# A change to a kernel

A Trainium2 kernel in raw Bass. Each change is traced through the code before it is run; then its result is given, and at the end why.

## The inputs

From the reference program:

~~~python
kernel_name = 'mk_metaformer_d1_conv_nchw256_r4_e2d788'
_drawn_inputs = setup_inputs
def setup_inputs(seed: int=0):
    np.random.seed(seed)
    _w = jnp.asarray
    def _rec_inputs():
        import jax
        import jax.numpy as jnp
        _gk = jax.random.key(seed)
        x = -0.000125 + 0.9999 * jax.random.normal(jax.random.fold_in(_gk, 1), (32, 64, 16, 16), jnp.float32)
        return x
    x = _rec_inputs()
    def _L0_conv_setup():
        import jax, jax.numpy as jnp
        import numpy as np
        _E2M1_GRID = np.array([0.0, 0.5, 1.0, 1.5, 2.0, 3.0, 4.0, 6.0], dtype=np.float32)
        _E2M1_MIDS = np.array([0.25, 0.75, 1.25, 1.75, 2.5, 3.5, 5.0], dtype=np.float32)
        _BLOCK = 16
        def fake_quant_nvfp4(t):
            shape = t.shape
            v = t.reshape(-1, _BLOCK)
            amax = jnp.max(jnp.abs(v), axis=-1, keepdims=True)
            exp = jnp.ceil(jnp.log2(jnp.maximum(amax, jnp.float32(1e-30)) / 6.0))
            scale = jnp.where(amax > 0, jnp.exp2(exp), jnp.float32(1.0))
            u = v / scale
            a = jnp.abs(u)
            grid = jnp.asarray(_E2M1_GRID, dtype=t.dtype)
            mids = jnp.asarray(_E2M1_MIDS, dtype=t.dtype)
            idx = jnp.digitize(a, mids)
            q = jnp.sign(u) * grid[idx]
            return (q * scale).reshape(shape)
        key = jax.random.key(seed)
        kx, kw = jax.random.split(key)
        x = jax.random.normal(kx, (32, 64, 16, 16), dtype=jnp.float32)
        w = jax.random.normal(kw, (64, 64, 3, 3), dtype=jnp.float32) * 0.05
        return {'x': x, 'w': w}
    _L0_conv_all = _L0_conv_setup()
    _L0_conv_in = {k: v for k, v in _L0_conv_all.items() if k in ('w',)}
    del _L0_conv_all
    def _L0_ffn_setup():
        import jax, jax.numpy as jnp
        import numpy as np
        B, T, D, H, E = (16, 1024, 64, 128, 8)
        key = jax.random.key(seed)
        ks = jax.random.split(key, 5)
        x = jax.random.normal(ks[0], (B, T, D), dtype=jnp.float32)
        gate_w = jax.random.normal(ks[1], (D, E), dtype=jnp.float32) * 0.02
        gate_b = jnp.zeros((E,), dtype=jnp.float32)
        W1 = jax.random.normal(ks[2], (E, D, H), dtype=jnp.float32) * 0.02
        b1 = jnp.zeros((E, H), dtype=jnp.float32)
        W2 = jax.random.normal(ks[3], (E, H, D), dtype=jnp.float32) * 0.02
        b2 = jnp.zeros((E, D), dtype=jnp.float32)
        return {'x': x, 'gate_w': gate_w, 'gate_b': gate_b, 'W1': W1, 'b1': b1, 'W2': W2, 'b2': b2}
    _L0_ffn_all = _L0_ffn_setup()
    _L0_ffn_in = {k: v for k, v in _L0_ffn_all.items() if k in ('gate_w', 'gate_b', 'W1', 'b1', 'W2', 'b2')}
    del _L0_ffn_all
    return {'x': x, 'L0_conv_w': _L0_conv_in['w'], 'L0_ffn_gate_w': _L0_ffn_in['gate_w'], 'L0_ffn_gate_b': _L0_ffn_in['gate_b'], 'L0_ffn_W1': _L0_ffn_in['W1'], 'L0_ffn_b1': _L0_ffn_in['b1'], 'L0_ffn_W2': _L0_ffn_in['W2'], 'L0_ffn_b2': _L0_ffn_in['b2']}
def setup_inputs(seed=0):
    import zlib
    import numpy as np
    out = dict(_drawn_inputs(seed))
    spreads = {'L0_ffn_gate_b': (0.0, 0.666), 'L0_ffn_b1': (0.0, 0.8), 'L0_ffn_b2': (0.0, 0.592)}
    factors = {'L0_ffn_gate_w': 5.115, 'L0_ffn_W1': 8.0, 'L0_ffn_W2': 8.0}
    for name, (base, spread) in spreads.items():
        noise = np.random.default_rng([zlib.crc32(name.encode()), seed]).standard_normal(out[name].shape)
        drawn = base * np.exp(spread * noise) if base else spread * noise
        out[name] = jnp.asarray(drawn.astype(out[name].dtype))
    for name, factor in factors.items():
        out[name] = (out[name] * factor).astype(out[name].dtype)
    return out
~~~

## The kernel

This version passes the check below. Parts that the changes do not touch are left out, as marked.

~~~python
import concourse.bass as bass
from concourse import mybir
from contextlib import ExitStack
IMAGES, CH, SIDE = 32, 64, 16
PIX = SIDE * SIDE
EXPERTS, HIDDEN = 8, 128
TAPS = 9
PAIRS = IMAGES // 2
NCH = 8
COLS = PAIRS * PIX
W = COLS // NCH
TILES = W // 128
GROUPS = 2 * TILES
CTOK = GROUPS * 128
BLK = 16
PAD = SIDE + 2
HALF_IN = CH // 2
# ... lines 18 to 25 stand in the diff
SIGN_BIT = -0x80000000
ABS_MASK = 0x7FFFFFFF
MAGIC = 1.5 * 2.0 ** 22
ONE_BITS_2 = 0x7F000000
BELOW_4_3 = 1.33333325386047363281
AMAX_FLOOR = 1e-30
WSCALE = 2.0 ** 13
E2M1_MIDS = (5.0, 3.5, 2.5, 1.75, 1.25, 0.75, 0.25)
def program(nc, x, conv_w, gate_w, gate_b, W1, b1, W2, b2, out):
    fp32, fp16, bf16 = mybir.dt.float32, mybir.dt.float16, mybir.dt.bfloat16
    i32, u32 = mybir.dt.int32, mybir.dt.uint32
    ALU, ACT, AX = mybir.AluOpType, mybir.ActivationFunctionType, mybir.AxisListType
    ds = bass.ds
    x_d = x.rearrange("(q r) c h w -> (r c) q (h w)", r=2)
    out_d = out.rearrange("(q r) c h w -> (r c) q (h w)", r=2)
# ... lines 41 to 46 stand in the diff
        def sb(name, shape, dt=fp32):
            return ctx.enter_context(nc.sbuf_tensor(name, shape, dt))
        def sem(name):
            return ctx.enter_context(nc.semaphore(name))
# ... lines 51 to 57 stand in the diff
        xT = sb("xT", [128, NCH * CTOK], fp16)
        ssum = sb("ssum", [128, NCH, GROUPS])
# ... lines 60 to 70 left out
        sel2 = sb("sel2", [128, GROUPS, EXPERTS])
        sel = sb("sel", [128, GROUPS, EXPERTS])
# ... lines 73 to 82 stand in the diff
        stack_id = sb("stack_id", [128, CH], bf16)
        iota_i = sb("iota_i", [128, GROUPS, EXPERTS], i32)
        iota_e = sb("iota_e", [128, GROUPS, EXPERTS])
        eps1 = sb("eps1", [128, 1])
# ... lines 87 to 93 stand in the diff
        w_amax = sb("w_amax", [128, EXPERTS + 1])
        w_gmax = sb("w_gmax", [128, EXPERTS + 1])
        w_pow = sb("w_pow", [128, EXPERTS + 1])
# ... lines 97 to 105 stand in the diff
        CWN = HALF_IN * TAPS
        cw_u, cw_a, cw_n, cw_m = (scratch[:, 2 * NW + k * CWN:2 * NW + (k + 1) * CWN] for k in range(4))
        cw_steps = scratch[:, 2 * NW + 4 * CWN:2 * NW + 11 * CWN].rearrange("p (k n) -> p k n", k=7)
        BLKS = W // BLK
        amax, bscale = (scratch[:, (6 + k) * NW:(6 + k) * NW + NCH * BLKS].rearrange("p (c b) -> p c b", c=NCH)
# ... lines 111 to 114 left out
        cw_scale = sb("cw_scale", [128, WBLK])
# ... lines 116 to 128 stand in the diff
        border_zero = sem("border_zero")
        w_amax_ready = sem("w_amax_ready")
        w_gmax_ready = sem("w_gmax_ready")
        w_inv_ready = sem("w_inv_ready")
# ... lines 133 to 138 left out
        cw_level_ready = sem("cw_level_ready")
# ... lines 140 to 147 stand in the diff
        ss1 = sem("ss1")
        std1 = sem("std1")
# ... lines 150 to 155 stand in the diff
        exponent_ready = sem("exponent_ready")
        magic_ready = sem("magic_ready")
# ... lines 158 to 164 stand in the diff
        std2 = sem("std2")
        rstd2 = sem("rstd2")
        xn2_ready = sem("xn2_ready")
        xh_ready = sem("xh_ready")
# ... lines 169 to 172 left out
        z_ready = sem("z_ready")
        exp_ready = sem("exp_ready")
# ... lines 175 to 190 stand in the diff
            held = []
            for k, (_, v) in enumerate(waits):
                if not isinstance(v, int):
                    if (eng.engine, k) not in turn:
                        turn[eng.engine, k] = eng.alloc_register(f"count{k}")
                    eng.reg_mov(turn[eng.engine, k], v)
                    v = turn[eng.engine, k]
                held.append(v)
            eng.wait_ge(const_ready, 5)
            for (s, _), v in zip(waits, held):
                eng.wait_ge(s, v)
        def bank(b, n=W):
            return ps[:, ds(b * W, n)]
# ... lines 204 to 206 left out
        def _(sp):
# ... lines 208 to 240 stand in the diff
            def link(ins):
                count[0] += 1
                ins.then_inc(pool_link, 1)
                pool.wait_ge(pool_link, count[0])
# ... lines 245 to 250 left out
            pool.affine_select(out=center[:, :], in_=center[:, :], fill=1.0 - 1.0 / CH, **diag).then_inc(const_ready, 1)
            pool.affine_select(out=identf[:, :], in_=identf[:, :], fill=1.0, **diag).then_inc(const_ready, 1)
# ... lines 253 to 256 left out
            pool.affine_select(out=stack_id[:, :], in_=stack_id[:, :], fill=1.0, compare_op=ALU.not_equal,
                               base=-CH, pattern=[[-1, CH]], channel_multiplier=1).then_inc(const_ready, 1)
            pool.memset(eps1[:, :], LN1_EPS)
            pool.memset(eps2[:, :], LN2_EPS)
            link(pool.iota(iota_i[:, :, :], pattern=[[0, GROUPS], [1, EXPERTS]], base=0, channel_multiplier=0))
# ... lines 262 to 267 stand in the diff
            link(last)
            pool.wait_ge(w_amax_ready, 1)
            pool.partition_all_reduce(w_gmax[:, :], w_amax[:, :], 128, bass.bass_isa.ReduceOp.max).then_inc(w_gmax_ready, 1)
            link(pool.tensor_tensor(cw_steps[:, 0:3, :], cw_steps[:, 0:3, :], cw_steps[:, 3:6, :], ALU.add))
# ... lines 272 to 278 stand in the diff
                               w_inv[:, 0:EXPERTS].unsqueeze(2).to_broadcast([128, EXPERTS, HIDDEN]), ALU.mult)
            pool.tensor_tensor(w_sc[:, NW:NW + EXPERTS], w_raw[:, NW:NW + EXPERTS],
# ... lines 281 to 319 stand in the diff
            def deviation(c, summed, eps, ready):
                act.wait_ge(summed, c + 1)
                act.activation(std[:, ds(c, 1), :], ssum[:, ds(c, 1), :], ACT.Sqrt, bias=eps[:, 0:1],
                               scale=1.0 / CH).then_inc(ready, 1)
# ... lines 324 to 326 left out
            with act.Fori(1, NCH) as c:
# ... lines 328 to 337 stand in the diff
                lanes = slice(r * CH, (r + 1) * CH)
# ... lines 339 to 344 stand in the diff
                               xn[:, ds(c * W, W)].rearrange("p (t r c) -> p t r c", r=2, c=CH), ACT.Copy).then_inc(xh_ready, 1)
            def take_xT(c):
                act.wait_ge(hlT_ready, c + 1)
                act.activation(xT[:, ds(c * CTOK, CTOK)], ps[:, :].bitcast(fp16)[:, ds(c * CTOK, CTOK)], ACT.Copy).then_inc(xT_ready, 1)
            def exponential(c):
                act.wait_ge(z_ready, c + 1)
                act.activation(ex[:, ds(c, 1), :, :], ex[:, ds(c, 1), :, :], ACT.Exp).then_inc(exp_ready, 1)
            for step in range(NCH + 6):
# ... lines 353 to 358 left out
                if 0 <= step - 5 < NCH:
# ... lines 360 to 385 stand in the diff
            base = [0]
            def link(ins, stand=False):
                count[0] += 1
                ins.then_inc(dve_link, 1)
                if stand:
# ... lines 391 to 403 stand in the diff
            link(dve.tensor_reduce(cw_max[:, :], blocks(cw), AX.X, ALU.max, apply_absolute_value=True))
            link(dve.tensor_scalar(cw_max[:, :], cw_max[:, :], AMAX_FLOOR, BELOW_4_3, ALU.max, ALU.mult))
# ... lines 406 to 408 left out
            link(dve.tensor_scalar(cw_inv[:, :], cw_inv[:, :], 4.0, None, ALU.mult))
            link(dve.tensor_tensor(blocks(cw_u), blocks(cw), wide(cw_inv), ALU.mult))
# ... lines 411 to 423 stand in the diff
                dve.wait_ge(squared, c + 1)
                dve.tensor_reduce(ssum[:, ds(c, 1), :].rearrange("p z g -> p (z g)"),
                                  by_group(work[:, ds(c * W, W)]), AX.X, ALU.add).then_inc(summed, 1)
            def invert(c, deviations, inverted):
                dve.wait_ge(deviations, c + 1)
                dve.reciprocal(rstd[:, ds(c, 1), :], std[:, ds(c, 1), :]).then_inc(inverted, 1)
            def normalise(c, inverted, ready):
                dve.wait_ge(inverted, c + 1)
                dve.tensor_tensor(by_group(xn[:, ds(c * W, W)]), by_group(bank(c)), wide_groups(rstd, c),
                                  ALU.mult).then_inc(ready, 1)
            def layernorm(squared, summed, deviations, inverted, ready):
                reduce_squares(0, squared, summed)
# ... lines 436 to 455 stand in the diff
            dve.wait_ge(cwx_zero, 1)
            for half in range(2):
                lanes = slice(half * CH, (half + 1) * CH)
                for r in range(2):
# ... lines 460 to 471 stand in the diff
                dve.tensor_scalar(amax[:, ds(c, 1), :], amax[:, ds(c, 1), :], AMAX_FLOOR, BELOW_4_3 * 2.0 ** 20,
                                  ALU.max, ALU.mult).then_inc(block_bound, 1)
            def block_magics(c):
                dve.wait_ge(block_bound, c + 1)
                dve.tensor_scalar(bscale[:, ds(c, 1), :].bitcast(i32), amax[:, ds(c, 1), :].bitcast(i32), EXP_MASK, MANT_TOP,
                                  ALU.bitwise_and, ALU.bitwise_or).then_inc(block_magic, 1)
            def magics(c):
                dve.wait_ge(block_magic, c + 1)
                dve.wait_ge(exponent_ready, c + 1)
                m = blk(xn[:, ds(c * W, W)])
                dve.scalar_tensor_tensor(m, m, MAGIC, bscale[:, ds(c, 1), :].rearrange("p z b -> p (z b)").unsqueeze(2).to_broadcast([128, BLKS, BLK]),
# ... lines 483 to 489 stand in the diff
            block_magics(0)
# ... lines 491 to 501 left out
            bias(NCH - 2)
# ... lines 503 to 512 stand in the diff
                dve.wait_ge(logits_done, c + 1)
                l = logit[:, ds(c, 1), :, :].rearrange("p z g e -> p (z g) e")
# ... lines 515 to 519 left out
                dve.tensor_tensor(ex[:, ds(c, 1), :, :].rearrange("p z g e -> p (z g) e"), l,
                                  m.unsqueeze(2).to_broadcast([128, GROUPS, EXPERTS]), ALU.subtract).then_inc(z_ready, 1)
            for c in range(3):
                shifted_logits(c)
            def route_copy(c):
                link(dve.tensor_copy(lcur[:, :, :], logit[:, ds(c, 1), :, :].rearrange("p z g e -> p (z g) e")), stand=True)
            def route_max(groups):
                for g in groups:
                    last = dve.max(top[:, g, :], lcur[:, g, :])
                link(last, stand=True)
            def route_index(groups):
                for g in groups:
                    last = dve.max_index(topi[:, g, :], top[:, g, :], lcur[:, g, :])
                link(last)
# ... lines 534 to 536 left out
            def route_sum(c):
                dve.wait_ge(exp_ready, c + 1)
                dve.tensor_reduce(esum[:, :], ex_of(c), AX.X, ALU.add)
            def route_select():
                dve.tensor_tensor(sel1[:, :, :], iota_e[:, :, :], wide_e(topi[:, :, 0:1]), ALU.is_equal)
                link(dve.tensor_tensor(sel2[:, :, :], iota_e[:, :, :], wide_e(topi[:, :, 1:2]), ALU.is_equal))
            def route_gates(c):
                dve.reciprocal(rsum[:, :], esum[:, :])
                link(dve.tensor_tensor(sel[:, :, :], sel1[:, :, :], sel2[:, :, :], ALU.add))
                link(dve.tensor_tensor(picked[:, :, :], ex_of(c), sel[:, :, :], ALU.mult))
                if not (isinstance(c, int) and c == 0):
# ... lines 548 to 584 stand in the diff
            route_index(range(GROUPS))
            shifted_logits(4)
            route_sum(0)
            route_select()
# ... lines 589 to 607 stand in the diff
            def center_chunk(c, src, done):
                for t in range(TILES):
                    col = c * W + t * 128
                    last = pe.matmul(ps[:, col:col + 128], src[:, col:col + 128], center[:, :], start=True, stop=True)
                last.then_inc(done, 1)
# ... lines 613 to 615 left out
            for c in range(NCH):
                if c == NCH - 2:
                    pe.wait_ge(xn1_ready, NCH)
                    pe.wait_ge(cwx_ready, 1)
                    for k in range(TAPS):
                        last = pe.matmul(ps[:, CWT + k * CH:CWT + (k + 1) * CH],
# ... lines 622 to 631 stand in the diff
                    last = pe.transpose(ps[:, col:col + 128], xn[:, col:col + 128], identf[:, :])
                last.then_inc(xnT_ready, 1)
            with pe.Fori(0, NCH) as c:
                pe.wait_ge(q_ready, c + 1)
                for k in range(TAPS):
                    last = pe.matmul(bank(c), cw_bd[:, k, :, :].rearrange("p r o -> p (r o)"),
                                     qpad[:, ds(2 * c, 2), k // 3:k // 3 + SIDE, k % 3:k % 3 + SIDE],
# ... lines 639 to 645 stand in the diff
                for g in range(GROUPS):
                    col = c * CTOK + g * 128
                    last = pe.transpose(ps[:, :].bitcast(fp16)[:, col:col + 128],
                                        hl[:, c, g, :, :].rearrange("p z c -> p (z c)"), identh[:, :])
                last.then_inc(hlT_ready, 1)
            def logits(c):
# ... lines 652 to 657 left out
                last.then_inc(logits_done, 1)
# ... lines 659 to 662 left out
                    logits(c - 2)
# ... lines 664 to 721 stand in the diff
    import numpy as np
# ... lines 723 to 735 left out
~~~

## The check

Each version is built for the chip and then run in the instruction-level simulator with its race detector on. The run must end, and the outputs must be finite and agree with the reference within bounds. A version can fail by a data race, a semaphore race, a deadlock, NaN or inf, wrong values, a read of memory that it has not written, or a refusal by the build. The simulator fills memory that was never written with NaN and refuses most reads of bytes that still belong to an earlier tile.

## Change 1, to the kernel above

~~~diff
--- before.py
+++ after.py
@@ -18,8 +18,7 @@
 WBLK = HALF_IN * TAPS // BLK
 LN1_EPS, LN2_EPS = 1e-6, 1e-5
 UNITS = EXPERTS
-P_RING = 4
-H_PAIR = [0, 1, 2, 0, 1, 2, 0, 1]
+H_RING = 4
 G2_LAG = 2
 EXP_MASK = 0x7F800000
 MANT_TOP = 0x00400000
@@ -41,6 +40,7 @@
     cw_d = conv_w.rearrange("o (f i) a b -> f o (i a b)", f=2)
     W1_d = W1.rearrange("e d h -> d e h")
     W2_d = W2.rearrange("e h d -> h e d")
+    rows = nc.dram_tensor("gate_rows", [NCH, EXPERTS * GROUPS, 128], mybir.dt.float32, kind="Internal").ap()
     row_of = lambda v: v.rearrange("(a n) -> a n", a=1)
     ctx = ExitStack()
     with ctx:
@@ -51,7 +51,7 @@
         x_sb = sb("x_sb", [128, COLS])
         x2 = sb("x2", [128, COLS])
         work = sb("work", [128, COLS])
-        p_sb = work[:, :].rearrange("p (k n) -> p k n", k=P_RING)
+        h_sb = work[:, :].rearrange("p (k n) -> p k n", k=H_RING)
         xn = sb("xn", [128, COLS])
         qpad = sb("qpad", [128, PAIRS, PAD, PAD], bf16)
         hl = sb("hl", [128, NCH, GROUPS, 2, CH], fp16)
@@ -73,10 +73,8 @@
         picked = sb("picked", [128, GROUPS, EXPERTS])
         gate = sb("gate", [128, EXPERTS, GROUPS])
         gateT = sb("gateT", [EXPERTS * GROUPS, 128])
-        gate8 = sb("gate8", [128, CTOK])
-        grow = sb("grow", [1, EXPERTS * CTOK])
-        gbc = sb("gbc", [128, EXPERTS, CTOK])
-        o_sb = sb("o_sb", [128, 2, W])
+        gbc = sb("gbc", [128, 2, EXPERTS, W])
+        y_sb = sb("y_sb", [128, H_RING, W])
         center = sb("center", [128, 128])
         identf = sb("identf", [128, 128])
         identh = sb("identh", [128, 128], fp16)
@@ -87,7 +85,7 @@
         eps2 = sb("eps2", [128, 1])
         NW = EXPERTS * HIDDEN
         w_raw = sb("w_raw", [128, NW + EXPERTS])
-        scratch = gbc[:, :, :].rearrange("p e n -> p (e n)")
+        scratch = gbc[:, :, :, :].rearrange("p s e n -> p (s e n)")
         w_sc = scratch[:, 0:NW + EXPERTS]
         w_hi = sb("w_hi", [128, NW + EXPERTS], fp16)
         w_lo = sb("w_lo", [128, NW + EXPERTS], fp16)
@@ -97,9 +95,9 @@
         w_inv = sb("w_inv", [128, EXPERTS + 1])
         w_back = sb("w_back", [128, EXPERTS + 1])
         w2_sb = sb("w2_sb", [128, EXPERTS, CH])
-        b1_raw = sb("b1_raw", [EXPERTS, HIDDEN])
-        b1_sb = sb("b1_sb", [128, EXPERTS])
-        b2_sb = sb("b2_sb", [128, CH])
+        bias_raw = sb("bias_raw", [EXPERTS, HIDDEN + 2 * CH])
+        bias_sb = sb("bias_sb", [128, 2 * EXPERTS])
+        b1_sb, b2_sb = bias_sb[:, 0:EXPERTS], bias_sb[:, EXPERTS:2 * EXPERTS]
         gb_row = sb("gb_row", [1, EXPERTS])
         gb_sb = sb("gb_sb", [128, EXPERTS])
         cw = sb("cw", [128, HALF_IN * TAPS])
@@ -116,13 +114,12 @@
         cw_x = sb("cw_x", [128, TAPS, 2, 2, HALF_IN], bf16)
         cw_bd = sb("cw_bd", [128, TAPS, 2, CH], bf16)
         ps = ctx.enter_context(nc.psum_tensor("ps", [128, 8 * W], fp32))
-        ACC, SPARE = 6, 7
+        Y, SPARE = 4, 6
         CWT = (NCH - 2) * W
-        B1T = NCH * W - 128
+        BT = NCH * W - 128
         x_in = [sem(f"x_in{c}") for c in range(NCH)]
         w_in = sem("w_in")
         cw_in = sem("cw_in")
-        w2_in = sem("w2_in")
         b_in = sem("b_in")
         const_ready = sem("const_ready")
         pool_link = sem("pool_link")
@@ -140,8 +137,8 @@
         cwx_ready = sem("cwx_ready")
         cwT_ready = sem("cwT_ready")
         cwbd_ready = sem("cwbd_ready")
-        b1T_ready = sem("b1T_ready")
-        b1_ready = sem("b1_ready")
+        bT_ready = sem("bT_ready")
+        bias_ready = sem("bias_ready")
         dve_link = sem("dve_link")
         cent1 = sem("cent1")
         sq1 = sem("sq1")
@@ -150,6 +147,7 @@
         rstd1 = sem("rstd1")
         xn1_ready = sem("xn1_ready")
         xnT_ready = sem("xnT_ready")
+        v_ready = sem("v_ready")
         block_max = sem("block_max")
         block_bound = sem("block_bound")
         block_magic = sem("block_magic")
@@ -158,7 +156,9 @@
         biased_ready = sem("biased_ready")
         q_ready = sem("q_ready")
         conv_done = sem("conv_done")
+        conv_taken = sem("conv_taken")
         x2_ready = sem("x2_ready")
+        x2_last = sem("x2_last")
         cent2 = sem("cent2")
         sq2 = sem("sq2")
         ss2 = sem("ss2")
@@ -175,16 +175,14 @@
         gate_ready = sem("gate_ready")
         gateT_done = sem("gateT_done")
         gateT_ready = sem("gateT_ready")
-        gate8_zero = sem("gate8_zero")
-        grow_in = sem("grow_in")
-        gate8_in = sem("gate8_in")
-        gbc_ready = sem("gbc_ready")
+        rows_out = sem("rows_out")
+        gbc_in = [[sem(f"gbc_in{s}{h}") for h in range(2)] for s in range(2)]
         g1_done = sem("g1_done")
         gelu_done = sem("gelu_done")
-        p_ready = sem("p_ready")
         g2_done = sem("g2_done")
-        o_ready = sem("o_ready")
-        o_stored = [sem("o_stored0"), sem("o_stored1")]
+        weighted = sem("weighted")
+        added = sem("added")
+        out_stored = sem("out_stored")
         block = ctx.enter_context(nc.Block())
         turn = {}
         def wait_alone(eng, *waits):
@@ -208,33 +206,42 @@
             for c in range(NCH):
                 sp.dma_start(x_sb[:, c * W:(c + 1) * W].rearrange("p (q n) -> p q n", n=PIX),
                              x_d[:, 2 * c:2 * c + 2, :]).then_inc(x_in[c], 16)
-            def gate_rows(c):
-                wait_alone(sp, (gateT_ready, c + 1))
-                if not (isinstance(c, int) and c == 0):
-                    wait_alone(sp, (gbc_ready, UNITS * c))
-                sp.dma_start(grow[0:1, :], gateT[:, :]).then_inc(grow_in, 16)
-                if not (isinstance(c, int) and c == 0):
-                    wait_alone(sp, (g2_done, UNITS * (c - 1) + 1))
-                sp.dma_start(gate8[0:EXPERTS, :], gateT[:, :]).then_inc(gate8_in, 16)
-            def store(c, slot):
-                wait_alone(sp, (o_ready, c + 1))
-                sp.dma_start(out_d[:, ds(2 * c, 2), :],
-                             o_sb[:, slot, :].rearrange("p (q n) -> p q n", n=PIX)).then_inc(o_stored[slot], 16)
-            sp.dma_start(b1_raw[:, :], b1).then_inc(b_in, 16)
+            for half in range(2):
+                sp.dma_start(w_raw[half * CH:(half + 1) * CH, 0:NW].rearrange("p (e h) -> p e h", e=EXPERTS),
+                             W1_d).then_inc(w_in, 16)
+                sp.dma_start(w_raw[half * CH:(half + 1) * CH, NW:NW + EXPERTS], gate_w).then_inc(w_in, 16)
+            sp.dma_start(bias_raw[:, 0:HIDDEN], b1).then_inc(b_in, 16)
+            for r in range(2):
+                sp.dma_start(bias_raw[:, HIDDEN + r * CH:HIDDEN + (r + 1) * CH], b2).then_inc(b_in, 16)
             sp.dma_start(gb_row[0:1, :], row_of(gate_b)).then_inc(b_in, 16)
             sp.dma_start(w2_sb[:, :, :], W2_d).then_inc(b_in, 16)
-            sp.wait_ge(gate8_zero, 2)
-            sp.dma_start(b2_sb[0:EXPERTS, :], b2).then_inc(b_in, 16)
-            gate_rows(0)
-            gate_rows(1)
+            def spread_gates(c, slot):
+                wait_alone(sp, (gateT_ready, c + 1))
+                sp.dma_start(rows[ds(c, 1), :, :].rearrange("z k n -> (z k) n"), gateT[:, :]).then_inc(rows_out, 16)
+                if isinstance(c, int) and c < 2:
+                    wait_alone(sp, (rows_out, 16 * (c + 1)))
+                else:
+                    wait_alone(sp, (rows_out, 16 * (c + 1)), (weighted, UNITS * (c - 1)))
+                for h in range(2):
+                    experts = slice(h * EXPERTS // 2, (h + 1) * EXPERTS // 2)
+                    for r in range(2):
+                        row = rows[ds(c, 1), :, :].rearrange("z (e r t) n -> (z r) e (t n)", e=EXPERTS, r=2)
+                        sp.dma_start(gbc[r * CH:(r + 1) * CH, slot, experts, :],
+                                     row[r, experts, :].partition_broadcast(CH)).then_inc(gbc_in[slot][h], 16)
+            def store(c):
+                wait_alone(sp, (added, UNITS * (c + 1)))
+                sp.dma_start(out_d[:, ds(2 * c, 2), :],
+                             x2[:, ds(c * W, W)].rearrange("p (q n) -> p q n", n=PIX)).then_inc(out_stored, 16)
+            spread_gates(0, 0)
+            spread_gates(1, 1)
             with sp.Fori(0, (NCH - 2) // 2) as i:
                 for s in range(2):
-                    store(2 * i + s, s)
-                    gate_rows(2 * i + s + 2)
-            store(NCH - 2, 0)
-            store(NCH - 1, 1)
-            for s in range(2):
-                sp.wait_ge(o_stored[s], 16 * (NCH // 2))
+                    spread_gates(2 * i + s + 2, s)
+                    store(2 * i + s)
+            store(NCH - 2)
+            store(NCH - 1)
+            sp.wait_ge(out_stored, 16 * NCH)
+            sp.wait_ge(rows_out, 16 * NCH)
         @block.gpsimd
         def _(pool):
             count = [0]
@@ -262,6 +269,7 @@
             pool.tensor_copy(iota_e[:, :, :], iota_i[:, :, :]).then_inc(const_ready, 1)
             pool.memset(cw_bd[:, :, :, :].rearrange("p a b c -> p (a b c)").bitcast(fp32), 0.0)
             pool.memset(cw_x[:, :, :, :, :].rearrange("p a b c d -> p (a b c d)").bitcast(fp32), 0.0).then_inc(cwx_zero, 1)
+            pool.memset(qpad[:, :, :, :].rearrange("p a b c -> p (a b c)").bitcast(fp32), 0.0).then_inc(border_zero, 1)
             pool.wait_ge(cw_abs_ready, 1)
             for k, (mid, step) in enumerate(zip(E2M1_MIDS, (4.0, 2.0, 2.0, 1.0, 1.0, 1.0, 1.0))):
                 last = pool.tensor_scalar(cw_steps[:, k, :], cw_a[:, :], mid, step, ALU.is_ge, ALU.mult)
@@ -272,7 +280,6 @@
             link(pool.tensor_tensor(cw_steps[:, 0, :], cw_steps[:, 0, :], cw_steps[:, 1, :], ALU.add))
             link(pool.tensor_tensor(cw_steps[:, 2, :], cw_steps[:, 2, :], cw_steps[:, 6, :], ALU.add))
             pool.tensor_tensor(cw_m[:, :], cw_steps[:, 0, :], cw_steps[:, 2, :], ALU.add).then_inc(cw_level_ready, 1)
-            pool.memset(qpad[:, :, :, :].rearrange("p a b c -> p (a b c)").bitcast(fp32), 0.0).then_inc(border_zero, 1)
             pool.wait_ge(w_inv_ready, 1)
             pool.tensor_tensor(w_sc[:, 0:NW].rearrange("p (e h) -> p e h", e=EXPERTS),
                                w_raw[:, 0:NW].rearrange("p (e h) -> p e h", e=EXPERTS),
@@ -281,39 +288,46 @@
                                w_inv[:, EXPERTS:EXPERTS + 1].to_broadcast([128, EXPERTS]), ALU.mult).then_inc(w_sc_ready, 1)
             pool.wait_ge(w_hi_ready, 1)
             pool.tensor_tensor(w_lo[:, :], w_sc[:, :], w_hi[:, :], ALU.subtract).then_inc(w_lo_ready, 1)
-            pool.wait_ge(b_in, 64)
+            pool.wait_ge(b_in, 80)
             pool.partition_broadcast(gb_sb[:, :], gb_row[0:1, :], 128).then_inc(gb_ready, 1)
             pool.wait_ge(border_zero, 1)
-            with pool.Fori(0, NCH) as c:
+            def quantised(c):
                 pool.wait_ge(biased_ready, c + 1)
                 pool.tensor_tensor(qpad[:, ds(2 * c, 2), 1:SIDE + 1, 1:SIDE + 1],
                                    work[:, ds(c * W, W)].rearrange("p (q h w) -> p q h w", q=2, h=SIDE),
                                    xn[:, ds(c * W, W)].rearrange("p (q h w) -> p q h w", q=2, h=SIDE),
                                    ALU.subtract).then_inc(q_ready, 1)
+            def residual(c):
+                pool.wait_ge(conv_taken, c + 1)
+                pool.tensor_tensor(x2[:, ds(c * W, W)], x2[:, ds(c * W, W)], x_sb[:, ds(c * W, W)], ALU.add).then_inc(x2_ready, 1)
+            quantised(0)
+            quantised(1)
+            with pool.Fori(2, NCH) as c:
+                quantised(c)
+                residual(c - 2)
+            residual(NCH - 2)
             with pool.Fori(0, NCH) as c:
                 pool.wait_ge(xh_ready, c + 1)
                 pool.tensor_tensor(hl[:, ds(c, 1), :, 1, :].rearrange("p z (r t) c -> p (z t) r c", r=2),
                                    xn[:, ds(c * W, W)].rearrange("p (t r c) -> p t r c", r=2, c=CH),
                                    hl[:, ds(c, 1), :, 0, :].rearrange("p z (r t) c -> p (z t) r c", r=2),
                                    ALU.subtract).then_inc(xl_ready, 1)
-            def broadcast_gates(c):
-                pool.wait_ge(grow_in, 16 * (c + 1))
-                for e in range(EXPERTS):
-                    if not (isinstance(c, int) and c == 0):
-                        wait_alone(pool, (p_ready, UNITS * (c - 1) + e + 1))
-                    pool.partition_broadcast(gbc[:, e, :], grow[0:1, e * CTOK:(e + 1) * CTOK], 128).then_inc(gbc_ready, 1)
-            broadcast_gates(0)
+            def add_unit(c, u):
+                n = UNITS * c + u
+                pool.wait_ge(weighted, n + 1)
+                if not (isinstance(n, int) and n == 0):
+                    pool.wait_ge(added, n)
+                pool.tensor_tensor(x2[:, ds(c * W, W)], x2[:, ds(c * W, W)], y_sb[:, u % H_RING, :],
+                                   ALU.add).then_inc(added, 1)
+            for u in range(UNITS):
+                add_unit(0, u)
             with pool.Fori(1, NCH) as c:
-                broadcast_gates(c)
+                for u in range(UNITS):
+                    add_unit(c, u)
         @block.scalar
         def _(act):
             for half in range(2):
                 act.dma_start(cw[half * CH:(half + 1) * CH, :], cw_d[half, :, :]).then_inc(cw_in, 16)
-            for half in range(2):
-                act.dma_start(w_raw[half * CH:(half + 1) * CH, 0:NW].rearrange("p (e h) -> p e h", e=EXPERTS),
-                              W1_d).then_inc(w_in, 16)
-            for half in range(2):
-                act.dma_start(w_raw[half * CH:(half + 1) * CH, NW:NW + EXPERTS], gate_w).then_inc(w_in, 16)
             def square(c, centered, squared):
                 act.wait_ge(centered, c + 1)
                 act.activation(work[:, ds(c * W, W)], bank(c), ACT.Square).then_inc(squared, 1)
@@ -328,10 +342,15 @@
                 square(c, cent1, sq1)
                 deviation(c - 1, ss1, eps1, std1)
             deviation(NCH - 1, ss1, eps1, std1)
+            def take_v(c):
+                act.wait_ge(xnT_ready, c + 1)
+                act.activation(work[:, ds(c * W, W)], bank(c), ACT.Copy).then_inc(v_ready, 1)
+            for c in range(NCH - 2):
+                take_v(c)
             act.wait_ge(w_sc_ready, 1)
             act.activation(w_hi[:, :], w_sc[:, :], ACT.Copy).then_inc(w_hi_ready, 1)
-            act.wait_ge(b1T_ready, 1)
-            act.activation(b1_sb[:, :], ps[:, B1T:B1T + EXPERTS], ACT.Copy).then_inc(b1_ready, 1)
+            act.wait_ge(bT_ready, 1)
+            act.activation(bias_sb[:, :], ps[:, BT:BT + 2 * EXPERTS], ACT.Copy).then_inc(bias_ready, 1)
             act.wait_ge(cwT_ready, 1)
             act.wait_ge(cwx_zero, 1)
             for r in range(2):
@@ -339,6 +358,11 @@
                 last = act.activation(cw_bd[lanes, :, r, :],
                                       ps[lanes, CWT:CWT + TAPS * CH].rearrange("p (k o) -> p k o", k=TAPS), ACT.Copy)
                 last.then_inc(cwbd_ready, 1)
+            for c in range(NCH - 2, NCH):
+                take_v(c)
+            with act.Fori(0, NCH - 1) as c:
+                act.wait_ge(conv_done, c + 1)
+                act.activation(x2[:, ds(c * W, W)], bank(c), ACT.Copy).then_inc(conv_taken, 1)
             def high_half(c):
                 act.wait_ge(xn2_ready, c + 1)
                 act.activation(hl[:, ds(c, 1), :, 0, :].rearrange("p z (r t) c -> p (z t) r c", r=2),
@@ -360,26 +384,30 @@
                     take_xT(step - 5)
                 if step >= NCH + 2:
                     exponential(step - NCH - 2)
+            def take_gateT(c, bank_at):
+                act.wait_ge(gateT_done, c + 1)
+                if not (isinstance(c, int) and c == 0):
+                    act.wait_ge(rows_out, 16 * c)
+                act.activation(gateT[:, :], ps[0:EXPERTS * GROUPS, bank_at * W:bank_at * W + 128],
+                               ACT.Copy).then_inc(gateT_ready, 1)
+            take_gateT(0, 0)
             for c in range(4, NCH):
                 exponential(c)
-            def take_gateT(c):
-                act.wait_ge(gateT_done, c + 1)
-                if not (isinstance(c, int) and c == 0):
-                    act.wait_ge(grow_in, 16 * c)
-                    act.wait_ge(gate8_in, 16 * c)
-                act.activation(gateT[:, :], ps[0:EXPERTS * GROUPS, SPARE * W:SPARE * W + 128], ACT.Copy).then_inc(gateT_ready, 1)
-            def gelus(c, last=False):
+            def gelus(c, gates=True):
                 for u in range(UNITS):
-                    act.wait_ge(g1_done, UNITS * c + u + 1)
-                    h = bank(2 * H_PAIR[u], 2 * W)
-                    act.activation(h, h, ACT.Gelu, bias=b1_sb[:, u:u + 1], scale=w_back[:, u:u + 1]).then_inc(gelu_done, 1)
-                    if u == 6 and not last:
-                        take_gateT(c + 1)
-            take_gateT(0)
+                    n = UNITS * c + u
+                    act.wait_ge(g1_done, n + 1)
+                    if not (isinstance(n, int) and n < H_RING):
+                        act.wait_ge(g2_done, n - H_RING + 1)
+                    act.activation(h_sb[:, u % H_RING, :], bank(2 * (u % 2), 2 * W), ACT.Gelu,
+                                   bias=b1_sb[:, u:u + 1], scale=w_back[:, u:u + 1]).then_inc(gelu_done, 1)
+                    if u == 2 and gates:
+                        take_gateT(c + 1, SPARE)
             act.activation(std[:, 0, 0:1], eps1[:, 0:1], ACT.Gelu)
-            with act.Fori(0, NCH - 1) as c:
+            gelus(0)
+            with act.Fori(1, NCH - 1) as c:
                 gelus(c)
-            gelus(NCH - 1, last=True)
+            gelus(NCH - 1, gates=False)
         @block.vector
         def _(dve):
             count = [0]
@@ -391,13 +419,6 @@
                     wait_alone(dve, (dve_link, base[0] + count[0]))
                 else:
                     dve.wait_ge(dve_link, base[0] + count[0])
-            def loop(first, last, per, body):
-                start = count[0]
-                with dve.Fori(first, last) as c:
-                    base[0], count[0] = (c - first) * per + start, 0
-                    body(c)
-                    assert count[0] == per, count[0]
-                base[0], count[0] = 0, start + per * (last - first)
             dve.wait_ge(cw_in, 32)
             blocks = lambda t: t[:, :].rearrange("p (b k) -> p b k", k=BLK)
             wide = lambda t: t[:, :].unsqueeze(2).to_broadcast([128, WBLK, BLK])
@@ -411,13 +432,6 @@
             dve.tensor_scalar(cw_a[:, :].bitcast(i32), cw_u[:, :].bitcast(i32), ABS_MASK, None,
                               ALU.bitwise_and).then_inc(cw_abs_ready, 1)
             dve.tensor_scalar(cw_u[:, :].bitcast(i32), cw_u[:, :].bitcast(i32), SIGN_BIT, None, ALU.bitwise_and)
-            dve.wait_ge(w_in, 64)
-            dve.tensor_reduce(w_amax[:, 0:EXPERTS], w_raw[:, 0:NW].rearrange("p (e h) -> p e h", e=EXPERTS), AX.X,
-                              ALU.max, apply_absolute_value=True)
-            dve.tensor_reduce(w_amax[:, EXPERTS:EXPERTS + 1], w_raw[:, NW:NW + EXPERTS], AX.X,
-                              ALU.max, apply_absolute_value=True).then_inc(w_amax_ready, 1)
-            dve.memset(gate8[:, :], 0.0).then_inc(gate8_zero, 1)
-            dve.memset(b2_sb[:, :], 0.0).then_inc(gate8_zero, 1)
             def wide_groups(t, c):
                 return t[:, ds(c, 1), :].rearrange("p z g -> p (z g)").unsqueeze(2).to_broadcast([128, GROUPS, CH])
             def reduce_squares(c, squared, summed):
@@ -436,20 +450,18 @@
                 reduce_squares(1, squared, summed)
                 invert(0, deviations, inverted)
                 with dve.Fori(2, NCH) as c:
-                    normalise(c - 2, inverted, ready)
                     reduce_squares(c, squared, summed)
                     invert(c - 1, deviations, inverted)
+                    normalise(c - 2, inverted, ready)
+                invert(NCH - 1, deviations, inverted)
                 normalise(NCH - 2, inverted, ready)
-                invert(NCH - 1, deviations, inverted)
                 normalise(NCH - 1, inverted, ready)
             layernorm(sq1, ss1, std1, rstd1, xn1_ready)
-            dve.wait_ge(w_gmax_ready, 1)
-            link(dve.tensor_scalar(w_gmax[:, :], w_gmax[:, :], AMAX_FLOOR, None, ALU.max))
-            link(dve.tensor_scalar(w_pow[:, :].bitcast(i32), w_gmax[:, :].bitcast(i32), EXP_MASK, None, ALU.bitwise_and))
-            link(dve.tensor_scalar(w_inv[:, :].bitcast(i32), w_pow[:, :].bitcast(i32), -1.0, float(ONE_BITS_2), ALU.mult, ALU.add))
-            dve.tensor_scalar(w_back[:, :], w_pow[:, :], 1.0 / WSCALE, None, ALU.mult)
-            link(dve.tensor_scalar(w_inv[:, :], w_inv[:, :], WSCALE, None, ALU.mult))
-            dve.engine_nop().then_inc(w_inv_ready, 1)
+            dve.wait_ge(w_in, 64)
+            dve.tensor_reduce(w_amax[:, 0:EXPERTS], w_raw[:, 0:NW].rearrange("p (e h) -> p e h", e=EXPERTS), AX.X,
+                              ALU.max, apply_absolute_value=True)
+            dve.tensor_reduce(w_amax[:, EXPERTS:EXPERTS + 1], w_raw[:, NW:NW + EXPERTS], AX.X,
+                              ALU.max, apply_absolute_value=True).then_inc(w_amax_ready, 1)
             dve.wait_ge(cw_level_ready, 1)
             link(dve.tensor_tensor(blocks(cw_a), blocks(cw_m), wide(cw_scale), ALU.mult))
             link(dve.tensor_tensor(cw_n[:, :].bitcast(i32), cw_a[:, :].bitcast(i32), cw_u[:, :].bitcast(i32), ALU.bitwise_or))
@@ -460,12 +472,20 @@
                     last = dve.tensor_copy(cw_x[lanes, :, r, half, :],
                                            cw_n[lanes, :].rearrange("p (i k) -> p k i", k=TAPS))
             last.then_inc(cwx_ready, 1)
+            dve.wait_ge(w_gmax_ready, 1)
+            link(dve.tensor_scalar(w_gmax[:, :], w_gmax[:, :], AMAX_FLOOR, None, ALU.max))
+            link(dve.tensor_scalar(w_pow[:, :].bitcast(i32), w_gmax[:, :].bitcast(i32), EXP_MASK, None, ALU.bitwise_and))
+            link(dve.tensor_scalar(w_inv[:, :].bitcast(i32), w_pow[:, :].bitcast(i32), -1.0, float(ONE_BITS_2), ALU.mult, ALU.add))
+            dve.tensor_scalar(w_back[:, :], w_pow[:, :], 1.0 / WSCALE, None, ALU.mult)
+            link(dve.tensor_scalar(w_inv[:, :], w_inv[:, :], WSCALE, None, ALU.mult))
+            dve.engine_nop().then_inc(w_inv_ready, 1)
             blk = lambda a: a.rearrange("p (b k) -> p b k", k=BLK)
             def block_maxima(c):
                 dve.wait_ge(xnT_ready, c + 1)
                 dve.tensor_reduce(amax[:, ds(c, 1), :].rearrange("p z b -> p (z b)"), blk(bank(c)), AX.X, ALU.max, apply_absolute_value=True).then_inc(block_max, 1)
             def exponents(c):
-                dve.tensor_scalar(xn[:, ds(c * W, W)].bitcast(i32), bank(c).bitcast(i32), EXP_MASK, None,
+                dve.wait_ge(v_ready, c + 1)
+                dve.tensor_scalar(xn[:, ds(c * W, W)].bitcast(i32), work[:, ds(c * W, W)].bitcast(i32), EXP_MASK, None,
                                   ALU.bitwise_and).then_inc(exponent_ready, 1)
             def block_bounds(c):
                 dve.wait_ge(block_max, c + 1)
@@ -483,7 +503,7 @@
                                          ALU.mult, ALU.max).then_inc(magic_ready, 1)
             def bias(c):
                 dve.wait_ge(magic_ready, c + 1)
-                dve.tensor_tensor(work[:, ds(c * W, W)], bank(c), xn[:, ds(c * W, W)], ALU.add).then_inc(biased_ready, 1)
+                dve.tensor_tensor(work[:, ds(c * W, W)], work[:, ds(c * W, W)], xn[:, ds(c * W, W)], ALU.add).then_inc(biased_ready, 1)
             block_maxima(0)
             exponents(0)
             block_bounds(0)
@@ -503,10 +523,8 @@
             block_magics(NCH - 1)
             magics(NCH - 1)
             bias(NCH - 1)
-            def residual(c):
-                dve.wait_ge(conv_done, c + 1)
-                dve.tensor_tensor(x2[:, ds(c * W, W)], bank(c), x_sb[:, ds(c * W, W)], ALU.add).then_inc(x2_ready, 1)
-            loop(0, NCH, 0, residual)
+            dve.wait_ge(conv_done, NCH)
+            dve.tensor_tensor(x2[:, (NCH - 1) * W:], bank(NCH - 1), x_sb[:, (NCH - 1) * W:], ALU.add).then_inc(x2_last, 1)
             layernorm(sq2, ss2, std2, rstd2, xn2_ready)
             dve.wait_ge(gb_ready, 1)
             def shifted_logits(c):
@@ -548,37 +566,29 @@
                     dve.wait_ge(gateT_done, c)
                 dve.tensor_tensor(gate[:, :, :].rearrange("p e g -> p g e"), picked[:, :, :],
                                   wide_e(rsum[:, :].unsqueeze(2)), ALU.mult).then_inc(gate_ready, 1)
-            def weigh(c, u):
+            def weigh(c, u, slot, times):
                 n = UNITS * c + u
-                dve.wait_ge(gelu_done, n + 1)
-                dve.wait_ge(gbc_ready, n + 1)
-                if not (isinstance(n, int) and n < P_RING):
-                    dve.wait_ge(g2_done, n - P_RING + 1)
-                dve.tensor_tensor(p_sb[:, u % P_RING, :], bank(2 * H_PAIR[u], 2 * W), gbc[:, u, :],
-                                  ALU.mult).then_inc(p_ready, 1)
-            def finish(c, slot, stored):
-                dve.wait_ge(g2_done, UNITS * (c + 1))
-                if stored is not None:
-                    dve.wait_ge(o_stored[slot], stored)
-                dve.tensor_tensor(o_sb[:, slot, :], bank(ACC), x2[:, ds(c * W, W)], ALU.add).then_inc(o_ready, 1)
-            def ffn(c, slot_before, stored, route=True, first=False):
+                dve.wait_ge(g2_done, n + 1)
+                if u % (EXPERTS // 2) == 0:
+                    dve.wait_ge(gbc_in[slot][u // (EXPERTS // 2)], 32 * times)
+                if not (isinstance(n, int) and n < H_RING):
+                    dve.wait_ge(added, n - H_RING + 1)
+                dve.scalar_tensor_tensor(y_sb[:, u % H_RING, :], bank(Y + u % 2), b2_sb[:, u:u + 1],
+                                         gbc[:, slot, u, :], ALU.add, ALU.mult).then_inc(weighted, 1)
+            def ffn(c, slot, times, route=True):
                 for u in range(UNITS):
-                    weigh(c, u)
-                    if u == G2_LAG - 1 and not first:
-                        finish(c - 1, slot_before, stored)
+                    weigh(c, u, slot, times)
                     if route and u == 0:
-                        route_copy(c + 1)
-                        route_sum(c + 1)
+                        route_copy(c + 2)
+                        route_sum(c + 2)
                     if route and u == 1:
-                        route_max(range(GROUPS // 2))
+                        route_max(range(GROUPS))
                     if route and u == 2:
-                        route_max(range(GROUPS // 2, GROUPS))
+                        route_index(range(GROUPS))
                     if route and u == 3:
-                        route_index(range(GROUPS))
+                        route_select()
                     if route and u == 4:
-                        route_select()
-                    if route and u == 5:
-                        route_gates(c + 1)
+                        route_gates(c + 2)
             route_copy(0)
             route_max(range(GROUPS))
             shifted_logits(3)
@@ -589,19 +599,24 @@
             route_gates(0)
             for c in range(5, NCH):
                 shifted_logits(c)
-            PER = 7
-            ffn(0, None, None, first=True)
-            ffn(1, 0, None)
-            ffn(2, 1, None)
+            route_copy(1)
+            route_max(range(GROUPS))
+            route_index(range(GROUPS))
+            route_sum(1)
+            route_select()
+            route_gates(1)
+            PER = 6
+            ffn(0, 0, 1)
+            ffn(1, 1, 1)
             start = count[0]
             with dve.Fori(1, (NCH - 2) // 2) as i:
                 base[0], count[0] = (i - 1) * (2 * PER) + start, 0
                 for s in range(2):
-                    ffn(2 * i + 1 + s, s, 16 * i)
+                    ffn(2 * i + s, s, i + 1)
                 assert count[0] == 2 * PER, count[0]
             base[0], count[0] = 0, start + 2 * PER * ((NCH - 2) // 2 - 1)
-            ffn(NCH - 1, 0, 16 * (NCH // 2 - 1), route=False)
-            finish(NCH - 1, 1, 16 * (NCH // 2 - 1))
+            for s in range(2):
+                ffn(NCH - 2 + s, s, NCH // 2, route=False)
         @block.tensor
         def _(pe):
             pe.wait_ge(const_ready, 5)
@@ -622,10 +637,13 @@
                                          cw_x[:, k, :, :, :].rearrange("p a b c -> p (a b c)"), stack_id[:, :],
                                          start=True, stop=True)
                     last.then_inc(cwT_ready, 1)
-                    pe.wait_ge(b_in, 64)
-                    pe.transpose(ps[:, B1T:B1T + EXPERTS], b1_raw[:, :], identf[0:EXPERTS, 0:EXPERTS]).then_inc(b1T_ready, 1)
+                    pe.wait_ge(b_in, 80)
+                    for k in range(2):
+                        last = pe.transpose(ps[:, BT + k * EXPERTS:BT + (k + 1) * EXPERTS],
+                                            bias_raw[:, k * HIDDEN:(k + 1) * HIDDEN], identf[0:EXPERTS, 0:EXPERTS])
+                    last.then_inc(bT_ready, 1)
                     pe.wait_ge(cwbd_ready, 2)
-                    pe.wait_ge(b1_ready, 1)
+                    pe.wait_ge(bias_ready, 1)
                 pe.wait_ge(xn1_ready, c + 1)
                 for t in range(TILES):
                     col = c * W + t * 128
@@ -639,7 +657,10 @@
                                      start=(k == 0), stop=(k == TAPS - 1))
                 last.then_inc(conv_done, 1)
             for c in range(NCH):
-                pe.wait_ge(x2_ready, c + 1)
+                if c < NCH - 1:
+                    pe.wait_ge(x2_ready, c + 1)
+                else:
+                    pe.wait_ge(x2_last, 1)
                 center_chunk(c, x2, cent2)
             def transpose_halves(c):
                 pe.wait_ge(xl_ready, c + 1)
@@ -664,58 +685,51 @@
             logits(NCH - 2)
             logits(NCH - 1)
             def transpose_gates(c):
-                if isinstance(c, int) and c == 0:
-                    pe.wait_ge(gate_ready, 1)
-                    pe.wait_ge(z_ready, NCH)
+                if isinstance(c, int) and c <= 1:
+                    pe.wait_ge(gate_ready, c + 1)
+                    pe.wait_ge(z_ready, SPARE + 1 if c else 1)
                 else:
                     wait_alone(pe, (gate_ready, c + 1), (gateT_ready, c))
-                pe.transpose(ps[0:EXPERTS * GROUPS, SPARE * W:SPARE * W + 128],
+                at = 0 if isinstance(c, int) and c == 0 else SPARE * W
+                pe.transpose(ps[0:EXPERTS * GROUPS, at:at + 128],
                              gate[:, :, :].rearrange("p e g -> p (e g)"), identf[:, :]).then_inc(gateT_done, 1)
             def first_product(c, u):
-                if isinstance(c, int) and c == 0:
-                    if u < 3:
-                        pe.wait_ge(z_ready, 2 * (u + 1))
-                    else:
-                        pe.wait_ge(p_ready, u - 2)
-                elif u < 2:
-                    pe.wait_ge(p_ready, UNITS * c - 1 + u)
-                elif u > 2:
-                    pe.wait_ge(p_ready, UNITS * c + u - 2)
+                n = UNITS * c + u
+                if isinstance(n, int) and n < 2:
+                    pe.wait_ge(z_ready, 2 * (u + 1))
+                    pe.wait_ge(gateT_ready, 1)
+                else:
+                    pe.wait_ge(gelu_done, n - 1)
                 for w_half in (w_hi, w_lo):
                     for r in range(2):
-                        last = pe.matmul(bank(2 * H_PAIR[u] + r), w_half[:, u * HIDDEN:(u + 1) * HIDDEN],
+                        last = pe.matmul(bank(2 * (u % 2) + r), w_half[:, u * HIDDEN:(u + 1) * HIDDEN],
                                          xT[:, ds(c * CTOK + r * W, W)], start=(w_half is w_hi), stop=(w_half is w_lo))
                 last.then_inc(g1_done, 1)
             def second_product(c, u):
-                if u == 0:
-                    pe.wait_ge(gate8_in, 16 * (c + 1))
-                    if not (isinstance(c, int) and c == 0):
-                        pe.wait_ge(o_ready, c)
-                    if isinstance(c, int) and c == 0:
-                        pe.wait_ge(z_ready, ACC + 1)
-                    for r in range(2):
-                        pe.matmul(ps[r * CH:(r + 1) * CH, ACC * W:(ACC + 1) * W], b2_sb[:, :], gate8[:, r * W:(r + 1) * W],
-                                  start=True, stop=False)
-                pe.wait_ge(p_ready, UNITS * c + u + 1)
+                n = UNITS * c + u
+                pe.wait_ge(gelu_done, n + 1)
+                if isinstance(n, int) and n < 2:
+                    pe.wait_ge(z_ready, Y + u + 1)
+                else:
+                    pe.wait_ge(weighted, n - 1)
                 for r in range(2):
-                    last = pe.matmul(ps[r * CH:(r + 1) * CH, ACC * W:(ACC + 1) * W], w2_sb[:, u, :],
-                                     p_sb[:, u % P_RING, r * W:(r + 1) * W], start=False, stop=(u == UNITS - 1))
+                    last = pe.matmul(ps[r * CH:(r + 1) * CH, (Y + u % 2) * W:(Y + u % 2 + 1) * W], w2_sb[:, u, :],
+                                     h_sb[:, u % H_RING, r * W:(r + 1) * W], start=True, stop=True)
                 last.then_inc(g2_done, 1)
-            def ffn(c, route=True, first=False):
+            def ffn(c, gates=True, first=False):
                 for u in range(UNITS):
                     first_product(c, u)
-                    if first and u == 0:
-                        transpose_gates(0)
                     if u >= G2_LAG:
                         second_product(c, u - G2_LAG)
                     elif not first:
                         second_product(c - 1, u - G2_LAG + UNITS)
-                    if u == 6 and route:
+                    if u == 1 and gates:
                         transpose_gates(c + 1)
+            transpose_gates(0)
             ffn(0, first=True)
             with pe.Fori(1, NCH - 1) as c:
                 ffn(c)
-            ffn(NCH - 1, route=False)
+            ffn(NCH - 1, gates=False)
             for u in range(UNITS - G2_LAG, UNITS):
                 second_product(NCH - 1, u)
 def kernel(x, L0_conv_w, L0_ffn_gate_w, L0_ffn_gate_b, L0_ffn_W1, L0_ffn_b1, L0_ffn_W2, L0_ffn_b2):
~~~

### Trace

1. Hunks, with W=512, TILES=4, GROUPS=8, CTOK=1024, UNITS=8.
- Constants: `H_RING = 4` replaces P_RING and H_PAIR.
- `rows`: new DRAM tensor [8,64,128].
- SBUF: `h_sb` aliases `work`; `gbc` becomes [128,2,8,512]; `y_sb`, `bias_raw`, `bias_sb` are new; `scratch` still aliases `gbc`.
- PSUM: `Y, SPARE = 4, 6`, BT=3968 (bank 7). New semaphores: `v_ready`, `conv_taken`, `x2_last`, `rows_out`, `gbc_in`, `weighted`, `added`, `out_stored`.
- SP: weight and bias loads, `spread_gates`, `store` from `x2`.
- Pool: `qpad` memset moves earlier; `b_in` 80; `residual`; `add_unit`.
- ACT: `take_v` (bank c to `work`), `bias_sb` copy, conv copy into `x2`, `take_gateT(0, 0)`, gelu into `h_sb`.
- DVE: layernorm reordered, weight scaling moved later, `exponents` and `bias` read `work`, `x2_last`, `weigh`, routing two chunks ahead.
- PE: bias transposes, `cent2` waits, `transpose_gates`, both products rewritten.

2. Space, counts, operands. `gbc` is 2·8·512·4 = 32 KiB as before; `y_sb` adds 8 KiB while `gate8`, `grow`, `o_sb` go, so the total shrinks. `b_in` receives five DMAs (b1, b2 twice, gate_b, W2) = 80, matching both waits; `w_in` four = 64. Pool `residual` and `add_unit` touch only SBUF. `weigh` has one PSUM tensor input; `b2_sb[:, u:u + 1]` is a pointer scalar, written by the `bias_sb` copy from columns BT..BT+16. All legal.

3. `take_v`, the new reader of bank c. ACT:
`act.wait_ge(xnT_ready, c + 1)` then `act.activation(work[:, ds(c * W, W)], bank(c), ACT.Copy).then_inc(v_ready, 1)`.
DVE, unchanged:
`dve.wait_ge(xnT_ready, c + 1)` then `dve.tensor_reduce(amax..., blk(bank(c)), ...).then_inc(block_max, 1)`.
`bank(c)` is 512 fp32 columns on 128 partitions, one whole bank. Question: does any semaphore keep the two reads apart?
- c=0: DVE runs `block_maxima(0)` and then `exponents(0)`; `v_ready` is awaited only in `exponents`, after the reduce. ACT never waits on `block_max`.
- Indirect order for c=0: DVE reaches `block_maxima(0)` after `w_gmax_ready`, from Pool, which follows `w_amax_ready` from DVE itself; no ACT increment later than `std1` lies on that path. ACT reaches `take_v(0)` straight after `deviation(NCH - 1, ...)`. Unordered.
- c=1..5: `exponents(c - 1)` tells DVE that `take_v(c - 1)` ended, nothing about `take_v(c)`.
- c=6, 7: PE transposes these only after `cwbd_ready` 2 and `bias_ready`; the increment of `xnT_ready` to 7 can release ACT's `take_v(6)` and DVE's `block_maxima(6)` together. The DVE loop that calls them is left out (lines 491 to 501), but the definition carries only the `xnT_ready` wait.
The Trainium skill, "PSUM — Partial Sum Buffer", states that two engines on one bank and quadrant at once collide, ScalarE read against VectorE read included, with wrong data returned. Before the change DVE alone read these banks in this phase. This is an unguarded bank conflict on bank 0 and each later one.

4. Overwrite of `work` by `take_v(c)`. `reduce_squares(c)` read `work` chunk c; `xnT_ready` c+1 follows `xn1_ready` c+1, from `normalise(c)`, which follows `rstd1`, `std1`, `ss1` of chunk c. Closed. Progress: `take_v(0..5)` needs `xnT_ready` 6, which PE gives before the `c == NCH - 2` block, so the later `w_sc_ready` and `bT_ready` waits on ACT form no cycle with PE's `bias_ready` wait.

5. Conv writing bank c. PE waits `q_ready` c+1, from `quantised(c)`, after `biased_ready`, `magic_ready`, and `exponent_ready` (after `v_ready`) and `block_magic` (after `block_max`). Both readers of step 3 are finished by then.

6. Residual split. ACT copies chunks 0..6 (`conv_taken` reaches 7). Pool runs `residual(c - 2)` for c=2..7, that is 0..5, then `residual(6)`: `x2_ready` reaches 7, and PE waits at most 7, then `x2_last`. `center_chunk` overwrites bank c after `x2_ready` c+1, which follows the ACT copy. `square` into `work` chunk c follows `cent2`, hence the conv, hence `quantised(c)`. Counts agree.

7. Layernorm order. Trip c=2: `reduce_squares(2)`, `invert(1)`, `normalise(0)` waits `rstd` 1, given by `invert(0)`. Tail: `invert(7)` waits `std` 8, from the last `deviation`, after `reduce_squares(7)` in trip 7. No cycle.

8. Gates start. `transpose_gates(0)` writes bank 0 after `z_ready` 1; `first_product(0, 0)` waits `z_ready` 2 and `gateT_ready` 1, so `take_gateT(0, 0)` has left bank 0. `transpose_gates(1)` waits `z_ready` 7 for bank 6 and `gate_ready` 2. `route_gates(1)` waits `gateT_done` 1. Where the logits sit in PSUM is left out; these waits fit chunk c in bank c.

9. FFN cycle? DVE `route_gates(2)` sits after `weigh(0, 4)` and waits `gateT_done` 2, given at PE `ffn(0)` u=1. PE `transpose_gates(2)` in `ffn(1)` u=1 waits `gate_ready` 3, which needs `g2_done` 5, issued at `ffn(0)` u=6. ACT `take_gateT(2)` waits `rows_out` 32, from `spread_gates(1, 1)`. `weigh(2, 0)` needs `gbc_in[0][0]` 64; `spread_gates(2, 0)` waits `gateT_ready` 3 and `weighted` 8, both reachable in chunk 1. Last trip: i=2, s=1 spreads chunk 7 with `weighted` 48; DVE waits 32·4=128, four spreads per slot. PER: copy 1, max 1, index 1, select 1, gates 2 = 6. It runs through.

10. Rings. Gelu n writes `h_sb` slot u%4 after `g2_done` n-3. `first_product` reuses banks 0-1 or 2-3 after `gelu_done` n-1. `second_product` reuses bank 4 or 5 after `weighted` n-1; two column halves each with `start=True, stop=True` accumulate nothing. `y_sb` reuse waits `added` n-3; `store(c)` waits `added` 8(c+1). `rows_out` has one DMA in flight at a time. Each closes on its quoted wait.

11. Route neighbours. `route_sum` writes `esum` with no link; the later `stand=True` link in `route_max` lies before `reciprocal`. `rsum` is covered by two links before `gate` is written. Shapes: `rows` index (e r t) matches `gate` as (e g) with g=(r t).

12. Weighing. Counts, rings and cycles close in steps 2 and 4 to 11. Step 3 does not: ACT's `take_v(c)` and DVE's `block_maxima(c)` read the same PSUM bank on the same `xnT_ready` value with no order either way, on every schedule, and this comes early, before the conv. Whether the detector reports a read against a read, the Trainium skill does not say; the check counts a PSUM bank conflict as a data race. The forecast is a failure by that conflict, first on bank 0.

Verdict before the run: it fails with a data race (chance of passing: 22 in 100).

### Result

The version failed with a data race.

~~~text
PsumBankConflict: PSUM bank conflict (core 0): DVE READ(ps) and the earlier Activation READ(ps) both use PSUM bank 0, partitions 0-31, and nothing orders them: the earlier instruction is Activation instruction #20 and engine DVE is only synchronized with Activation instructions through #19.
Prior Instruction I-469 : ACT Activation wait:S[xnT_ready]>=1 out=[dt.float32@work_set:[[4096, 128], [1, 512]]] in=[dt.float32@ps_set:[[4096, 128], [1, 512]], 0, 1, 0] func=ActivationFunctionType.Copy  update:S[v_ready]++1
Current Instruction I-813 : DVE TensorReduce wait:S[xnT_ready]>=1 out=[dt.float32@gbc_set+6144:[[8192, 128], [1, 32]]] in=[dt.float32@ps_set:[[4096, 128], [16, 32], [1, 16]]] op=AluOpType.max axis=AxisListType.X apply_absolute_value=True  update:S[block_max]++1
~~~

## Trying a fix

Step 3 found it: I-469 is `take_v(0)`, I-813 `block_maxima(0)`, both released by `xnT_ready` 1 on bank 0, with DVE synchronized only through Activation #19, one short of #20. The repair lets the reduce await `v_ready` and read the copy in `work`.

~~~diff
--- before.py
+++ after.py
@@ -482,6 +482,6 @@
             blk = lambda a: a.rearrange("p (b k) -> p b k", k=BLK)
             def block_maxima(c):
-                dve.wait_ge(xnT_ready, c + 1)
-                dve.tensor_reduce(amax[:, ds(c, 1), :].rearrange("p z b -> p (z b)"), blk(bank(c)), AX.X, ALU.max, apply_absolute_value=True).then_inc(block_max, 1)
+                dve.wait_ge(v_ready, c + 1)
+                dve.tensor_reduce(amax[:, ds(c, 1), :].rearrange("p z b -> p (z b)"), blk(work[:, ds(c * W, W)]), AX.X, ALU.max, apply_absolute_value=True).then_inc(block_max, 1)
             def exponents(c):
                 dve.wait_ge(v_ready, c + 1)
~~~

ACT becomes the only reader of each bank in this phase, and the fp32 copy holds the same values. `bias(c)` overwrites that chunk of `work` only after `block_max` has led to `magic_ready`. `take_v(6)` waits on weight and bias steps that DVE feeds before `block_maxima(0)`, so no cycle appears. The space total is unchanged. The remaining risk is a later fault in the rewritten FFN that this stop hid; its rings and counts close on a recount. Chance of passing: 82 in 100.

The patched version passed the check.

The run confirms that moving the wait and the operand together is enough, and that no second fault stops this check; it does not test the two changed lines separately. The patched version was not run on a chip. It cures the fault; the overlap that it ends, of the reduce with ACT's copy of the same chunk, was the collision itself. ACT's `take_v` could instead wait on `block_max`, with the reduce still reading the bank; that was not run. For chunk 0 the wait in `exponents` now repeats one that DVE has already passed; the calls for the other chunks are left out.

## Why change 1 failed

The deciding rule is in the Trainium skill, "PSUM — Partial Sum Buffer": two engines may not use one bank and quadrant at once, even if both only read. `block_maxima` stood unchanged in the earlier passing kernel, where `exponents` and `bias` also read the bank on DVE, so no second engine read it in that phase.

A chip would be harmed whenever the two reads overlap in time: that page reports status 1004 and mostly wrong read data (not run on a chip).

The trace in hindsight. The forecast of a failure was right, and step 3 decided it. The message settles step 12's doubt: the detector reports a read against a read.

Step 10 says "two column halves"; the two matmuls read column halves of `h_sb` but write partition halves, 0-63 and 64-127, of the same 512 columns. Step 11's "link in `route_max` lies before `reciprocal`" covers `esum` only inside `ffn`; for chunks 0 and 1 `route_sum` follows `route_max`, and the link in `route_select` covers it. Step 6's guard by `x2_ready` c+1 and the ACT copy holds for banks 0 to 6; for bank 7 the guard is `x2_last`, after DVE's own read.

Step 3's cases c=1 to 7 rested on the left-out DVE lines, and step 8 left the banks of the logits open.

To carry over. When a change adds a PSUM copy on a second engine, list every access to that bank and quadrant by another engine and check that it is ordered against the copy, before it or after it. A reader moved to the SBUF copy must wait for that copy. A shared wait on the producer alone leaves two readers unordered.
